# A change to a kernel

A Trainium2 kernel in Tile for eight cores. Each change is traced through the code before it is run; then its result is given, and at the end why.

## The inputs

From the reference program:

~~~python
kernel_name = 'mk_recurrent_d1_jaxref_r4_dbd21a'
_drawn_inputs = setup_float32
def setup_float32(seed: int=0):
    np.random.seed(seed)
    _w = jnp.asarray
    def _L0_attn_setup():
        import jax, jax.numpy as jnp
        import numpy as np
        K_FACTOR = 0.5
        key = jax.random.key(0)
        k1, k2, k3, k4 = jax.random.split(key, 4)
        B, S, H, I = (1, 512, 1024, 2752)
        x = jax.random.normal(k1, (B, S, H), dtype=jnp.float32)
        w_gate = jax.random.normal(k2, (I, H), dtype=jnp.float32) * 0.02
        w_up = jax.random.normal(k3, (I, H), dtype=jnp.float32) * 0.02
        w_down = jax.random.normal(k4, (H, I), dtype=jnp.float32) * 0.02
        return {'x': x, 'w_gate': w_gate, 'w_up': w_up, 'w_down': w_down}
    _L0_attn_in = _L0_attn_setup()
    def _L0_ffn_setup():
        import jax, jax.numpy as jnp
        import numpy as np
        D = 1024
        F = 2752
        B, S = (4, 512)
        key = jax.random.key(0)
        k_x, k_g, k_u, k_d = jax.random.split(key, 4)
        scale = 0.02
        return {'x': jax.random.normal(k_x, (B, S, D), dtype=jnp.float32), 'W_gate': jax.random.normal(k_g, (F, D), dtype=jnp.float32) * scale, 'W_up': jax.random.normal(k_u, (F, D), dtype=jnp.float32) * scale, 'W_down': jax.random.normal(k_d, (D, F), dtype=jnp.float32) * scale}
    _L0_ffn_in = _L0_ffn_setup()
    _d = {'L0_attn_x': _L0_attn_in['x'], 'L0_attn_w_gate': _L0_attn_in['w_gate'], 'L0_attn_w_up': _L0_attn_in['w_up'], 'L0_attn_w_down': _L0_attn_in['w_down'], 'L0_ffn_W_gate': _L0_ffn_in['W_gate'], 'L0_ffn_W_up': _L0_ffn_in['W_up'], 'L0_ffn_W_down': _L0_ffn_in['W_down']}
    _x0 = _d['L0_attn_x']
    _d['L0_attn_x'] = jax.random.normal(jax.random.fold_in(jax.random.key(0), 1), (4, 512, 1024), dtype=_x0.dtype)
    del _x0
    return _d
def setup_float32(seed=0):
    import zlib
    import numpy as np
    out = dict(_drawn_inputs(seed))
    spreads = {}
    factors = {}
    for name, (base, spread) in spreads.items():
        noise = np.random.default_rng([zlib.crc32(name.encode()), seed]).standard_normal(out[name].shape)
        drawn = base * np.exp(spread * noise) if base else spread * noise
        out[name] = jnp.asarray(drawn.astype(out[name].dtype))
    for name, factor in factors.items():
        out[name] = (out[name] * factor).astype(out[name].dtype)
    return out
def setup_inputs():
    return {k: jnp.asarray(v).astype(jnp.bfloat16) for k, v in setup_float32(0).items()}
~~~

## The kernel

This version passes the check below.

~~~python
import concourse.bass as bass
from concourse import mybir
from concourse.masks import make_identity
F32 = mybir.dt.float32
BF = mybir.dt.bfloat16
F16 = mybir.dt.float16
U16 = mybir.dt.uint16
A = mybir.AluOpType
AF = mybir.ActivationFunctionType
E = mybir.EngineType
ALL = ("core_a", "core_b", "hbm")
D = 1024
I = 2752
W = I // 8
KEEP = I - I // 2
NB = 22
NP = NB * 128
Q = I // 4
WIN = W - 32
LAST = Q - 32
PIECES = {
    0: ((0, 64), (64, 64), (128, 64), (192, 64), (256, 88)),
    1: ((0, 128), (128, 128), (256, 88)),
}
CHUNKS = ((0, 8), (8, 8), (16, 6))
ROUNDS = ((0, 0, D), (1, 0, 512), (1, 512, 256), (1, 768, 256))
RG = [list(range(8))]
MATS = ["L0_attn_w_gate", "L0_attn_w_up", "L0_ffn_W_gate", "L0_ffn_W_up", "L0_ffn_W_down", "L0_attn_w_down"]
def input_shard_spec():
    spec = {name: (ALL, None) for name in MATS if "W_gate" not in name and "W_up" not in name}
    spec["L0_attn_x"] = (("core_a", "core_b"), "hbm", None)
    return spec
def kernel(tc, ins, outs):
    nc = tc.nc
    x = ins["L0_attn_x"]
    out = outs[0]
    SYNC = mybir.DependencyInfo(mybir.DependencyClass.Sync, mybir.DependencyReason.DATA)
    with (
        tc.sbuf_pool(name="sb", bufs=1) as sb,
        tc.psum_pool(name="ps", bufs=1) as ps,
    ):
        ident = sb.tile([128, 128], BF, name="ident")
        make_identity(nc, ident[:])
        eps = sb.tile([128, 1], F32, name="eps")
        nc.vector.memset(eps[:], 1e-5)
        uniq = sb.tile([128, 1], F32, name="uniq")
        xs = sb.tile([128, 2, D], BF, name="xs")
        xnT = sb.tile([128, 8, 256], BF, name="xnT")
        hT = sb.tile([128, NB, 256], BF, name="hT")
        hTa = sb.tile([128, NB, 256], BF, name="hTa")
        sk = sb.tile([128, 4 * NP], BF, name="sk", tag="sk", bufs=1)
        s = [sk[:, t * NP:(t + 1) * NP] for t in range(2)]
        key = [sk[:, (2 + t) * NP:(3 + t) * NP].bitcast(F16) for t in range(2)]
        kb = [key[t].bitcast(U16) for t in range(2)]
        send_a = sb.tile([128, 2 * I + 6 * D], BF, name="send_a", tag="sendA", bufs=1)
        send_d = [sb.tile([128, NB * 128], BF, name=f"send_d{i}") for i in range(2)]
        nat = {}
        slots = {}
        last_tr = {}
        def by_rank(ap):
            return ap.rearrange("p (r f) -> p r f", r=8)
        def load_rows(m, a0, a1, engines=(nc.sync,), after=None):
            if m not in nat:
                nat[m] = sb.tile([128, 12 * 256], BF, name=f"nat{m}", tag="nat", bufs=2)
            w = ins[MATS[m]]
            for b in range(4):
                eng = engines[b * len(engines) // 4]
                part = nat[m][32 * b:32 * b + 32, :]
                cols = slice(256 * b, 256 * b + 256)
                if m == 5:
                    d_ = [eng.dma_start(out=part[:, 0:4 * Q].rearrange("i (a r k) -> i a r k", a=4, r=2)[:, :, r, :],
                                        in_=w[:, W * (4 * r + b):W * (4 * r + b + 1)].rearrange("(a i) k -> i a k", i=32))
                          for r in range(2)]
                elif m == 4:
                    d_ = [eng.dma_start(out=part[:, 0:4 * Q].rearrange("i (a k) -> i a k", a=4),
                                        in_=w[:, Q * b:Q * b + Q].rearrange("(a i) k -> i a k", i=32))]
                elif m >= 2:
                    wv = w[:, :].rearrange("(b k) d -> k b d", b=4)
                    d_ = []
                    for j in range(a0, a1):
                        o = part[:, j * D:(j + 1) * D].rearrange("i (b d) -> i b d", b=4)
                        d_.append(eng.dma_start(out=o, in_=wv[bass.ds(offs[j], 32), :, cols]))
                else:
                    v = part.rearrange("i (a d) -> i a d", a=12)
                    n = min(a1, 10)
                    d_ = [eng.dma_start(out=v[:, a0:n, :], in_=w[32 * a0:32 * n, cols].rearrange("(a i) d -> i a d", i=32))]
                    if a1 == 11:
                        d_.append(eng.dma_start(out=v[:, 10, :], in_=w[WIN:W, cols]))
                if after is not None:
                    for q in d_:
                        tc.add_manual_dep(q.ins, last_tr[after].ins.name, SYNC, reason="load order")
        def send_ap(m, i):
            if m >= 4:
                k0, n = CHUNKS[i]
                return send_d[m - 4][:, k0 * 128:(k0 + n) * 128]
            if m >= 2:
                o = 2 * I + ((m - 2) * 3 + i) * D
                return send_a[:, o:o + D]
            off, w = PIECES[m][i]
            return send_a[:, m * I + off * 8:m * I + (off + w) * 8]
        def turn(m, i):
            if m == 5:
                k0, n = CHUNKS[i]
                iv = nat[m][:, 0:4 * Q].rearrange("p (a r k) -> p r a k", a=4, r=2)
                ov = send_d[1][:].rearrange("p (c r a d) -> p r a c d", r=2, a=4, d=32)
                c0, c1 = k0 // 2, min((k0 + n) // 2, 10)
                for r in range(2):
                    last_tr[m, i] = nc.vector.transpose(
                        ov[:, r, :, c0:c1, :], iv[:, r, :, 32 * c0:32 * c1].rearrange("p a (c i) -> p a c i", i=32))
                    if i == 2:
                        last_tr[m, i] = nc.vector.transpose(ov[:, r, :, 10, :], iv[:, r, :, WIN:W])
                return
            if m == 4:
                k0, n = CHUNKS[i]
                iv = nat[m][:, 0:4 * Q].rearrange("p (a k) -> p a k", a=4)
                ov = send_d[0][:].rearrange("p (c a d) -> p a c d", a=4, d=32)
                nf = n if i < 2 else n - 1
                last_tr[m, i] = nc.vector.transpose(
                    ov[:, :, k0:k0 + nf, :], iv[:, :, 32 * k0:32 * (k0 + nf)].rearrange("p a (c i) -> p a c i", i=32))
                if i == 2:
                    nc.vector.transpose(ov[:, :, 21, :], iv[:, :, LAST:Q])
                    tail = send_d[0][:, 21 * 128:22 * 128]
                    last_tr[m, i] = nc.vector.tensor_scalar(tail, tail, uniq[:], None, A.mult)
                return
            if m >= 2:
                sv = send_ap(m, i).rearrange("p (c b i) -> p b c i", c=8, b=4)
                nv = nat[m][:, i * D:(i + 1) * D].rearrange("p (b c d) -> p b c d", b=4, c=8)
                last_tr[m, i] = nc.vector.transpose(sv, nv)
                return
            off, w = PIECES[m][i]
            sv = send_ap(m, i).rearrange("p (c f) -> p c f", c=8)
            nv = nat[m][:].rearrange("p (a c d) -> p a c d", a=12, d=32)
            nfull = w // 32
            a0 = off // 32
            last_tr[m, i] = nc.vector.transpose(sv[:, :, 0:32 * nfull].rearrange("p c (a i) -> p a c i", i=32), nv[:, a0:a0 + nfull])
            if w % 32:
                last_tr[m, i] = nc.vector.transpose(sv[:, :, w - 32:w], nv[:, 10])
        def slot_tile(name):
            return sb.tile([128, 8 * D], BF, name=name, tag="slot", bufs=6)
        def width(m, i):
            return CHUNKS[i][1] * 128 if m >= 4 else D
        def send_piece(cc, k, sem):
            inc = cc.remote_dma_broadcast_einops(slots[k], send_ap(*k), remote_sem=sem, repeat="R p f -> S p R f")
            cc.wait_inc(sem, inc, acquire=[slots[k]])
        def gather(m):
            tiles = [slot_tile(f"slot{m}_{i}") for i in range(3)]
            for i in range(3):
                slots[m, i] = by_rank(tiles[i][:, 0:8 * width(m, i)])
            with tc.collective(replica_groups=RG, shared_outs=[u[:] for u in tiles], sems=3) as cc:
                for i in range(3):
                    send_piece(cc, (m, i), cc.sems[i])
        hflat = hTa[:].rearrange("p a b -> p (a b)")
        dump = [hflat[:, t * NP:(t + 1) * NP] for t in range(2)]
        cand = sb.tile([128, 1], F32, name="cand")
        cnt = sb.tile([128, 1], F32, name="cnt")
        stp = sb.tile([128, 1], F32, name="stp")
        nb = sb.tile([128, 1], F32, name="nb")
        sm = sb.tile([128, 1], F32, name="sm")
        sg1 = sb.tile([128, 1], F32, name="sg1")
        thr = sb.tile([128, 2], F32, name="thr")
        half = sb.tile([128, 1], F32, name="half")
        its = [iter(range(15)), iter(range(15))]
        def constants():
            nc.vector.memset(cand[:], 16384.0)
            nc.vector.memset(nb[:], 0.5 - 16384.0)
            nc.vector.memset(half[:], 0.5 + NP - I)
            for v in s + kb:
                nc.gpsimd.memset(v[:, 10 * 256:NP].rearrange("p (r i) -> p r i", i=32)[:, :, 0:8], 0)
            nc.vector.memset(uniq[:], 1.0)
            for b in range(4):
                nc.vector.memset(uniq[32 * b:32 * b + 16, :], 0.0)
        def search_dve():
            it = next(its[0])
            step = 8192.0 / (1 << it)
            nc.vector.tensor_scalar(dump[0], kb[0], cand[:], None, A.is_ge, A.add, accum_out=cnt[:])
            if it < 14:
                nc.vector.tensor_scalar(stp[:], cnt[:], float(KEEP), 2 * step, A.is_ge, A.mult)
                nc.vector.scalar_tensor_tensor(cand[:], stp[:], -step, cand[:], A.add, A.add)
            else:
                nc.vector.tensor_scalar(stp[:], cnt[:], float(KEEP), -1.0, A.is_ge, A.add)
                nc.vector.tensor_tensor(thr[:, 0:1], stp[:], cand[:], A.add)
        def search_act():
            it = next(its[1])
            step = 8192.0 / (1 << it)
            nc.scalar.activation(dump[1], kb[1], AF.Sign, bias=nb[:], accum_out=sm[:])
            nc.scalar.activation(sg1[:], sm[:], AF.Sign, bias=half[:])
            if it < 14:
                nc.scalar.activation(nb[:], sg1[:], AF.Identity, bias=nb[:], scale=-step)
        def search_end():
            nc.vector.tensor_scalar(stp[:], sg1[:], 0.0, -0.5, A.is_gt, A.add)
            nc.vector.tensor_tensor(thr[:, 1:2], stp[:], nb[:], A.subtract)
        st = [sb.tile([128, 2, 6], F32, name=f"st{t}") for t in range(2)]
        mv = [sb.tile([128, 2], F32, name=f"mv{t}") for t in range(2)]
        rs = [sb.tile([128, 1], F32, name=f"rs{t}") for t in range(2)]
        xn = [sb.tile([128, D], BF, name=f"xn{t}", tag="xn", bufs=2) for t in range(2)]
        def ln_stats(t):
            for j in range(2):
                nc.vector.bn_stats(st[t][:, j, :], xs[:, t, j * 512:(j + 1) * 512])
            nc.vector.bn_aggr(mv[t][:], st[t][:].rearrange("p a b -> p (a b)"))
            nc.scalar.activation(rs[t][:], mv[t][:, 1:2], AF.Sqrt, bias=eps[:])
        def ln_apply(t):
            nc.vector.reciprocal(rs[t][:], rs[t][:])
            nc.vector.tensor_scalar(xn[t][:].rearrange("p (c b d) -> p b c d", b=4, d=32),
                                    xs[:, t, :].rearrange("p (b c d) -> p b c d", b=4, d=32),
                                    mv[t][:, 0:1], rs[t][:], A.subtract, A.mult)
        def x_transposes(t):
            p = ps.tile([128, 8, 128], BF, name="tpx", tag="tp", bufs=2)
            for c in range(8):
                nc.tensor.transpose(p[:, c, :], xn[t][:, c * 128:(c + 1) * 128], ident[:])
            dst = xnT[:, :, t * 128:(t + 1) * 128]
            if t == 0:
                nc.scalar.copy(dst.bitcast(F32), p[:].bitcast(F32))
            else:
                nc.vector.tensor_copy(dst, p[:])
        def warm(n):
            p = ps.tile([128, 512], F32, name="warm", tag="mm", bufs=6)
            for i in range(n):
                nc.tensor.matmul(p[:, 0:128], lhsT=ident[:], rhs=ident[:], start=True, stop=True)
        def nop():
            pass
        def hidden(m, i, mid=nop):
            off, w = PIECES[m][i]
            sv = slots[m, i].rearrange("p r (c f) -> p r c f", c=8)
            per = 512 // w
            for r0 in range(0, 8, per):
                r1 = min(8, r0 + per)
                n = (r1 - r0) * w
                for t in range(2):
                    p = ps.tile([128, 512], F32, name="mm", tag="mm", bufs=6)
                    for c in range(8):
                        if c == 4 and r0 == 0 and t == 0:
                            mid()
                        nc.tensor.matmul(p[:, 0:n], lhsT=xnT[:, c, t * 128:(t + 1) * 128],
                                         rhs=sv[:, r0:r1, c, :], start=(c == 0), stop=(c == 7))
                    pv = p[:, 0:n].rearrange("p (r f) -> p r f", f=w)
                    nf = w // 32
                    def parts(ap):
                        v = ap.rearrange("p (c r i) -> p r c i", r=8, i=32)
                        yield v[:, r0:r1, off // 32:off // 32 + nf, :], pv[:, :, 0:32 * nf].rearrange("p r (c i) -> p r c i", i=32)
                        if w % 32:
                            yield v[:, r0:r1, 10, 8:32], pv[:, :, 32 * nf:w]
                    if m == 0:
                        for o, v in parts(s[t]):
                            nc.scalar.activation(o, v, AF.Silu)
                        for o, v in parts(key[t]):
                            nc.scalar.activation(o, v, AF.Silu)
                    else:
                        for o, v in parts(s[t]):
                            nc.vector.tensor_tensor(o, v, o, A.mult)
                    fill()
        def magnitudes(t):
            nc.vector.tensor_scalar(kb[t], kb[t], 0x7FFF, None, A.bitwise_and)
        def ffn(m, i):
            k0, n = CHUNKS[i]
            for q in range(0, n, 2):
                p = ps.tile([128, 512], F32, name="mm", tag="mm", bufs=6)
                for r in range(2):
                    for c in range(8):
                        nc.tensor.matmul(p[:, r * 256:(r + 1) * 256], lhsT=slots[m, i][:, q + r, c * 128:(c + 1) * 128],
                                         rhs=xnT[:, c, :], start=(c == 0), stop=(c == 7))
                hv = hT[:, k0 + q:k0 + q + 2, :].rearrange("p a b -> p (a b)")
                if m == 2:
                    nc.scalar.activation(hv, p[:], AF.Silu)
                else:
                    nc.vector.tensor_tensor(hv, p[:], hv, A.mult)
                fill()
        def mask(t, i):
            c = slice(i * NP // 2, (i + 1) * NP // 2)
            nc.vector.scalar_tensor_tensor(s[t][:, c], kb[t][:, c], thr[:, t:t + 1], s[t][:, c], A.is_ge, A.mult)
        def mask_transposes(t):
            for q in range(0, NB, 8):
                n = min(8, NB - q)
                p = ps.tile([128, 8, 128], BF, name="tph", tag="tp", bufs=2)
                for k in range(q, q + n):
                    nc.tensor.transpose(p[:, k - q, :], s[t][:, k * 128:(k + 1) * 128], ident[:])
                nc.scalar.copy(hTa[:, q:q + n, t * 128:(t + 1) * 128].bitcast(F32), p[:, 0:n, :].bitcast(F32))
        S0, S1 = search_dve, search_act
        def T(m, i):
            return lambda: turn(m, i)
        def M(t, i):
            return lambda: mask(t, i)
        plan = {
            (0, 0): [T(0, 3), T(0, 4)], (0, 2): [T(1, 0)], (0, 4): [T(1, 1)], (0, 6): [T(1, 2)],
            (1, 0): [S1], (1, 1): [T(2, 0)], (1, 2): [S1, S0], (1, 3): [T(2, 1)], (1, 4): [S1], (1, 5): [T(2, 2)],
            (1, 6): [S1, S0], (1, 8): [S1, S0], (1, 10): [S1, S0], (1, 11): [T(3, 0)],
            (2, 0): [S1, T(3, 1)], (2, 1): [S0], (2, 2): [S1, T(3, 2)], (2, 3): [S0], (2, 4): [S1, S0], (2, 5): [S0],
            (2, 6): [S1, S0], (2, 7): [S0], (2, 8): [S1, S0], (2, 9): [S0], (2, 10): [S1],
            (3, 0): [S1, T(4, 0)], (3, 1): [T(4, 1)], (3, 2): [S1, T(4, 2)], (3, 3): [S0], (3, 4): [S1, S0], (3, 5): [S0],
            (3, 6): [M(0, 0)], (3, 7): [T(5, 0)], (3, 8): [M(0, 1), search_end], (3, 9): [T(5, 1)], (3, 10): [T(5, 2), M(1, 0), M(1, 1)],
        }
        place = [0, 0]
        def stage(m):
            place[:] = [m, 0]
        def fill():
            for call in plan.pop(tuple(place), []):
                call()
            place[1] += 1
        with tc.manual_schedule(engines={E.PE, E.DVE, E.Activation}):
            first = [slot_tile(f"first{u}") for u in range(6)]
            for i in range(5):
                slots[0, i] = by_rank(first[i // 2][:, 4096 * (i % 2):4096 * (i % 2) + 64 * PIECES[0][i][1]])
            for i in range(3):
                slots[1, i] = by_rank(first[3 + i][:, 0:64 * PIECES[1][i][1]])
            load_rows(0, 0, 2, engines=(nc.sync, nc.scalar))
            nc.sync.dma_start(out=xs[:, 0, :], in_=x[0, 0:128, :])
            nc.scalar.dma_start(out=xs[:, 1, :], in_=x[0, 128:256, :])
            load_rows(0, 2, 6)
            with tc.collective(replica_groups=RG, shared_outs=[u[:] for u in first], sems=8) as cc:
                warm(36)
                turn(0, 0)
                send_piece(cc, (0, 0), cc.sems[0])
                load_rows(0, 6, 11, after=(0, 0))
                ln_stats(0)
                turn(0, 1)
                send_piece(cc, (0, 1), cc.sems[1])
                ln_apply(0)
                x_transposes(0)
                warm(10)
                ln_stats(1)
                turn(0, 2)
                send_piece(cc, (0, 2), cc.sems[2])
                load_rows(1, 0, 11, after=(0, 2))
                ln_apply(1)
                constants()
                stage(0)
                hidden(0, 0, lambda: x_transposes(1))
                send_piece(cc, (0, 3), cc.sems[3])
                send_piece(cc, (0, 4), cc.sems[4])
                hidden(0, 1)
                pid = nc.sync.partition_id()
                p6 = pid % 6
                offs = [32 * pid, 32 * pid + 256, nc.s_assert_within(32 * p6 - 16 * (p6 // 5) + 512, 512, LAST)]
                send_piece(cc, (1, 0), cc.sems[5])
                load_rows(2, 0, 3, after=(1, 0))
                hidden(0, 2)
                send_piece(cc, (1, 1), cc.sems[6])
                hidden(0, 3)
                send_piece(cc, (1, 2), cc.sems[7])
                load_rows(3, 0, 3, after=(1, 2))
                hidden(0, 4)
            magnitudes(1)
            magnitudes(0)
            stage(1)
            hidden(1, 0)
            hidden(1, 1)
            gather(2)
            load_rows(4, 0, 4)
            hidden(1, 2)
            stage(2)
            ffn(2, 0)
            gather(3)
            load_rows(5, 0, 4)
            ffn(2, 1)
            ffn(2, 2)
            stage(3)
            ffn(3, 0)
            gather(4)
            ffn(3, 1)
            ffn(3, 2)
            gather(5)
            assert not plan
            g = {}
            o16 = [sb.tile([128, D], BF, name=f"o16_{t}", tag="xn", bufs=2) for t in range(2)]
            ov = out[:, :, :].rearrange("a b d -> (a b) d").rearrange("(r t p) d -> t p r d", t=2, p=128)
            def down(m, h, t, cs, wn):
                p = ps.tile([128, 512], F32, name="mm", tag="mm", bufs=6)
                for k in range(NB):
                    j = k // 8
                    wv = slots[m, j].rearrange("p r (b d) -> p r b d", d=128)[:, cs // 128:(cs + wn) // 128, k - 8 * j, :]
                    nc.tensor.matmul(p[:, 0:wn], lhsT=h[:, k, t * 128:(t + 1) * 128], rhs=wv, start=(k == 0), stop=(k == NB - 1))
                return p
            def ffn_down(t, cs, wn):
                p = down(4, hT, t, cs, wn)
                g[t, cs] = sb.tile([128, 512], F32, name=f"g{t}_{cs}", tag="g", bufs=3)
                nc.scalar.activation(g[t, cs][:, 0:wn], p[:, 0:wn], AF.Silu)
            def attn_down(t, cs, wn):
                p = down(5, hTa, t, cs, wn)
                hs = slice(cs, cs + wn)
                gv = g[t, cs // 512 * 512][:, cs % 512:cs % 512 + wn]
                nc.vector.tensor_tensor(gv, p[:, 0:wn], gv, A.mult)
                nc.vector.tensor_tensor(o16[t][:, hs], gv, xs[:, t, hs], A.add)
            recvs = {}
            def ship(cc, k):
                t, c0, wid = ROUNDS[k]
                recv = recvs[k]
                inc = cc.remote_dma_broadcast_einops(recv, o16[t][:, c0:c0 + wid], remote_sem=cc.sems[k], repeat="R p f -> S p R f")
                cc.wait_inc(cc.sems[k], inc, acquire=[recv])
                nc.sync.dma_start(out=ov[t][:, :, c0:c0 + wid], in_=recv)
            ffn_down(0, 0, 512)
            mask_transposes(0)
            ffn_down(0, 512, 512)
            mask_transposes(1)
            land = [sb.tile([128, 4 * NP], BF, name="land0", tag="sk", bufs=1),
                    sb.tile([128, 2 * I + 6 * D], BF, name="land1", tag="sendA", bufs=1)]
            used = [0, 0]
            for k, (t, c0, wid) in enumerate(ROUNDS):
                recvs[k] = by_rank(land[t][:, used[t]:used[t] + 8 * wid])
                used[t] += 8 * wid
            with tc.collective(replica_groups=RG, shared_outs=[land[0][:], land[1][:]], sems=len(ROUNDS)) as cc:
                attn_down(0, 0, 512)
                attn_down(0, 512, 512)
                ship(cc, 0)
                ffn_down(1, 0, 512)
                attn_down(1, 0, 512)
                ship(cc, 1)
                ffn_down(1, 512, 512)
                attn_down(1, 512, 256)
                ship(cc, 2)
                attn_down(1, 768, 256)
                ship(cc, 3)
~~~

## The check

Each version is built for the chip and then run in the instruction-level simulator with its race detector on. The run must end, and the outputs must be finite and agree with the reference within bounds. A version can fail by a data race, a semaphore race, a deadlock, NaN or inf, wrong values, a read of memory that it has not written, or a refusal by the build. The simulator fills memory that was never written with NaN and refuses most reads of bytes that still belong to an earlier tile. Tile gives a tile its slot at its first write; tiles of one tag take their slots in the order in which the code first writes them, while other ready work may be reordered; a deadlock over slots is found when the kernel is built.

## Change 1, to the kernel above

~~~diff
--- before.py
+++ after.py
@@ -19,8 +19,8 @@
 WIN = W - 32
 LAST = Q - 32
 PIECES = {
-    0: ((0, 64), (64, 64), (128, 64), (192, 64), (256, 88)),
-    1: ((0, 128), (128, 128), (256, 88)),
+    0: ((0, 32), (32, 32), (64, 64), (128, 64), (192, 64), (256, 88)),
+    1: ((0, 64), (64, 64), (128, 128), (256, 88)),
 }
 CHUNKS = ((0, 8), (8, 8), (16, 6))
 ROUNDS = ((0, 0, D), (1, 0, 512), (1, 512, 256), (1, 768, 256))
@@ -193,9 +193,10 @@
         mv = [sb.tile([128, 2], F32, name=f"mv{t}") for t in range(2)]
         rs = [sb.tile([128, 1], F32, name=f"rs{t}") for t in range(2)]
         xn = [sb.tile([128, D], BF, name=f"xn{t}", tag="xn", bufs=2) for t in range(2)]
-        def ln_stats(t):
-            for j in range(2):
-                nc.vector.bn_stats(st[t][:, j, :], xs[:, t, j * 512:(j + 1) * 512])
+        def ln_stats(t, j):
+            nc.vector.bn_stats(st[t][:, j, :], xs[:, t, j * 512:(j + 1) * 512])
+            if j == 0:
+                return
             nc.vector.bn_aggr(mv[t][:], st[t][:].rearrange("p a b -> p (a b)"))
             nc.scalar.activation(rs[t][:], mv[t][:, 1:2], AF.Sqrt, bias=eps[:])
         def ln_apply(t):
@@ -218,18 +219,16 @@
                 nc.tensor.matmul(p[:, 0:128], lhsT=ident[:], rhs=ident[:], start=True, stop=True)
         def nop():
             pass
-        def hidden(m, i, mid=nop):
+        def hidden(m, i, ts=(0, 1)):
             off, w = PIECES[m][i]
             sv = slots[m, i].rearrange("p r (c f) -> p r c f", c=8)
-            per = 512 // w
+            per = min(8, 512 // w)
             for r0 in range(0, 8, per):
                 r1 = min(8, r0 + per)
                 n = (r1 - r0) * w
-                for t in range(2):
+                for t in ts:
                     p = ps.tile([128, 512], F32, name="mm", tag="mm", bufs=6)
                     for c in range(8):
-                        if c == 4 and r0 == 0 and t == 0:
-                            mid()
                         nc.tensor.matmul(p[:, 0:n], lhsT=xnT[:, c, t * 128:(t + 1) * 128],
                                          rhs=sv[:, r0:r1, c, :], start=(c == 0), stop=(c == 7))
                     pv = p[:, 0:n].rearrange("p (r f) -> p r f", f=w)
@@ -280,7 +279,7 @@
         def M(t, i):
             return lambda: mask(t, i)
         plan = {
-            (0, 0): [T(0, 3), T(0, 4)], (0, 2): [T(1, 0)], (0, 4): [T(1, 1)], (0, 6): [T(1, 2)],
+            (0, 3): [T(0, 4)], (0, 4): [T(0, 5)], (0, 6): [T(1, 0)], (0, 7): [T(1, 1)], (0, 9): [T(1, 2)], (0, 11): [T(1, 3)],
             (1, 0): [S1], (1, 1): [T(2, 0)], (1, 2): [S1, S0], (1, 3): [T(2, 1)], (1, 4): [S1], (1, 5): [T(2, 2)],
             (1, 6): [S1, S0], (1, 8): [S1, S0], (1, 10): [S1, S0], (1, 11): [T(3, 0)],
             (2, 0): [S1, T(3, 1)], (2, 1): [S0], (2, 2): [S1, T(3, 2)], (2, 3): [S0], (2, 4): [S1, S0], (2, 5): [S0],
@@ -297,47 +296,56 @@
             place[1] += 1
         with tc.manual_schedule(engines={E.PE, E.DVE, E.Activation}):
             first = [slot_tile(f"first{u}") for u in range(6)]
-            for i in range(5):
-                slots[0, i] = by_rank(first[i // 2][:, 4096 * (i % 2):4096 * (i % 2) + 64 * PIECES[0][i][1]])
-            for i in range(3):
-                slots[1, i] = by_rank(first[3 + i][:, 0:64 * PIECES[1][i][1]])
-            load_rows(0, 0, 2, engines=(nc.sync, nc.scalar))
+            for m in range(2):
+                for i, (off, w) in enumerate(PIECES[m]):
+                    o = 64 * (off % 128)
+                    slots[m, i] = by_rank(first[3 * m + off // 128][:, o:o + 64 * w])
             nc.sync.dma_start(out=xs[:, 0, :], in_=x[0, 0:128, :])
-            nc.scalar.dma_start(out=xs[:, 1, :], in_=x[0, 128:256, :])
+            load_rows(0, 0, 2)
+            nc.sync.dma_start(out=xs[:, 1, :], in_=x[0, 128:256, :])
             load_rows(0, 2, 6)
-            with tc.collective(replica_groups=RG, shared_outs=[u[:] for u in first], sems=8) as cc:
+            with tc.collective(replica_groups=RG, shared_outs=[u[:] for u in first], sems=10) as cc:
                 warm(36)
+                ln_stats(0, 0)
                 turn(0, 0)
                 send_piece(cc, (0, 0), cc.sems[0])
-                load_rows(0, 6, 11, after=(0, 0))
-                ln_stats(0)
+                ln_stats(0, 1)
                 turn(0, 1)
                 send_piece(cc, (0, 1), cc.sems[1])
                 ln_apply(0)
                 x_transposes(0)
-                warm(10)
-                ln_stats(1)
+                warm(6)
+                ln_stats(1, 0)
+                ln_stats(1, 1)
                 turn(0, 2)
                 send_piece(cc, (0, 2), cc.sems[2])
-                load_rows(1, 0, 11, after=(0, 2))
+                load_rows(0, 6, 11, after=(0, 2))
                 ln_apply(1)
+                stage(0)
+                hidden(0, 0, (0,))
+                x_transposes(1)
+                turn(0, 3)
+                send_piece(cc, (0, 3), cc.sems[3])
                 constants()
-                stage(0)
-                hidden(0, 0, lambda: x_transposes(1))
-                send_piece(cc, (0, 3), cc.sems[3])
+                hidden(0, 1, (0,))
+                hidden(0, 0, (1,))
+                hidden(0, 1, (1,))
                 send_piece(cc, (0, 4), cc.sems[4])
-                hidden(0, 1)
+                load_rows(1, 0, 11, after=(0, 4))
+                hidden(0, 2)
+                send_piece(cc, (0, 5), cc.sems[5])
                 pid = nc.sync.partition_id()
                 p6 = pid % 6
                 offs = [32 * pid, 32 * pid + 256, nc.s_assert_within(32 * p6 - 16 * (p6 // 5) + 512, 512, LAST)]
-                send_piece(cc, (1, 0), cc.sems[5])
-                load_rows(2, 0, 3, after=(1, 0))
-                hidden(0, 2)
-                send_piece(cc, (1, 1), cc.sems[6])
                 hidden(0, 3)
-                send_piece(cc, (1, 2), cc.sems[7])
-                load_rows(3, 0, 3, after=(1, 2))
+                send_piece(cc, (1, 0), cc.sems[6])
+                load_rows(2, 0, 3, after=(1, 1))
+                send_piece(cc, (1, 1), cc.sems[7])
                 hidden(0, 4)
+                send_piece(cc, (1, 2), cc.sems[8])
+                hidden(0, 5)
+                send_piece(cc, (1, 3), cc.sems[9])
+                load_rows(3, 0, 3, after=(1, 3))
             magnitudes(1)
             magnitudes(0)
             stage(1)
@@ -346,6 +354,7 @@
             gather(2)
             load_rows(4, 0, 4)
             hidden(1, 2)
+            hidden(1, 3)
             stage(2)
             ffn(2, 0)
             gather(3)
~~~

### Trace

1. The diff, in order.
 - `PIECES` grows to six pieces for matrix 0 and four for matrix 1. It sets offsets and widths in `send_a`, the `slots` views, and the trip counts of `hidden`.
 - `ln_stats` takes `j`; only `j == 1` runs `bn_aggr` and the Sqrt.
 - `hidden` loses `mid`, gains `ts`, and caps `per` at 8. It touches the PSUM tag "mm" and the number of `fill()` calls.
 - The `plan` keys of stage 0 change; the keys of stages 1 to 3 are unchanged.
 - The `first` views use offset `64 * (off % 128)`. The order and queue of the first loads change; `sems` goes from 8 to 10.
 - The prologue is reordered: statistics, sends, `constants()`, `x_transposes(1)`, and the loads of matrices 0 to 3 with new `after` keys.
 - `hidden(1, 3)` is added after `hidden(1, 2)`.

2. Do the pieces tile `W = 344`? Matrix 0: 32+32+64+64+64+88 = 344. Matrix 1: 64+64+128+88 = 344. `send_ap` places piece (0,1) at 256..512, and the last piece ends at 344·8 = 2752 = `I`. Every offset is a multiple of 32, so `off // 32` in `turn` and `parts` is exact. The cover is complete.

3. Do the receive views overlap? Matrix 0: `first[0]` holds 0..2048, 2048..4096 and 4096..8192; `first[1]` holds two views of 4096; `first[2]` holds 5632. Matrix 1: `first[3]` holds two of 4096, `first[4]` holds 8192, `first[5]` holds 5632. A tile has 8·1024 = 8192 elements, so the views are disjoint and fit.

4. Is a PSUM output within a bank? With w=32, `per = min(8, 16) = 8` and n=256. With w=64, n=512; with w=128, per=4 and n=512; with w=88, per=5 and n=440 then 264. All are at most 512 fp32, one 2 KiB bank, which is the limit that the Trainium skill's PSUM page gives. Without the cap `sv[:, 0:8]` would still be right. Pools stay at 6 "mm" plus 2 "tp" banks.

5. Are the layer-norm halves and x ready? `ln_stats(0, 0)` and `ln_stats(0, 1)` both precede `ln_apply(0)`, and likewise for t=1 before `ln_apply(1)`. `hidden(0, 0, (0,))` reads only `xnT[:, c, 0:128]`, written by `x_transposes(0)`. The calls with `(1,)` come after `x_transposes(1)`. No read of `xnT` precedes its write.

6. Does the later `constants()` clobber anything? It runs after `hidden(0, 0, (0,))`, which wrote column block 0 of `s[0]` and `key[0]`. The memsets touch only `10 * 256:NP`, rows `0:8`, while block 10 of `hidden` writes `8:32`. `uniq` is first read in `turn(4, 2)`, and `cand`, `nb`, `half` in stage 1. Nothing is overwritten.

7. Stage 0 fills by hand. `hidden(0,0,(0,))` makes fill 0; `hidden(0,1,(0,))` fill 1; `hidden(0,0,(1,))` fill 2; `hidden(0,1,(1,))` fill 3, which runs T(0,4). `send_piece(cc, (0, 4), ...)` and `after=(0, 4)` come next, so both are served. `hidden(0,2)` makes 4 (T(0,5)) and 5; then (0,5) is sent. `hidden(0,3)` makes 6 (T(1,0)) and 7 (T(1,1)); then (1,0) is sent, the load of matrix 2 waits on (1,1), and (1,1) is sent. `hidden(0,4)` makes 8 and 9 (T(1,2)); (1,2) is sent. `hidden(0,5)` makes 10 to 13, with T(1,3) at 11; (1,3) is sent and the load of matrix 3 waits on it. Semaphores 0 to 9 are each used once. Pieces (0,0) to (0,3) are turned directly before their sends.

8. Are the rows of matrix 0 loaded before their turns? (0,0) and (0,1) need rows 0 and 1; (0,2) needs 2, 3; (0,3) needs 4, 5: the loads `0, 2` and `2, 6` cover them. (0,4) needs 6, 7 and (0,5) needs 8 to 10, from the load `6, 11` written before fill 3. Each read follows its DMA in program order.

9. Stage 1 fills, with the unchanged keys. `hidden(1,0)` has w=64, per=8, one r0 and two t: fills 0 and 1. `hidden(1,1)` has w=64: fills 2 and 3. `hidden(1,2)` has w=128: fills 4 to 7. `hidden(1,3)` has w=88: fills 8 to 11. The total is 12, so every key up to (1, 11) is popped and `assert not plan` holds.

10. Does `gather(2)` still follow its three turns? It is called after `hidden(1, 1)`. Formerly two pieces of 128 columns gave fills 0 to 7, so `(1, 5): [T(2, 2)]` had run. Now only fills 0 to 3 have run: `(1, 1): [T(2, 0)]` and `(1, 3): [T(2, 1)]`. T(2,2) comes at fill 5, inside `hidden(1, 2)`, after the gather in program order.

11. What does the third send read? In `gather`, `send_piece(cc, (2, 2), cc.sems[2])` uses `send_ap(2, 2)`: o = 2·2752 + 2·1024 = 7552, so columns 7552..8576 of `send_a`. Its writers: matrices 0 and 1 end at 5504, T(2,0) writes 5504..6528, T(2,1) 6528..7552. T(2,2) is the sole writer of 7552..8576 so far, and no memset covers `send_a`. Could a dependency pull T(2,2) forward? Dependencies come from the traced order, so the later transpose becomes a write after the send's read, and DVE is in the `manual_schedule` engines. The send reads bytes that nothing has written.

12. Do those bytes matter? `slots[2, 2]` receives them on every core, and `ffn(2, 2)` uses it as `lhsT` for hidden blocks 16 to 21. The simulator's NaN fill would run through `AF.Silu` into `hT` and the output.

13. Does `load_rows(4, 0, 4)` also hang? It now precedes T(2,2) in the code, and `nat4` takes the slot of `nat2` (tag "nat", bufs=2). Its DMAs wait for T(2,2), which needs the send of (2,2) and earlier DVE work, none of which needs `nat4`. The chain gather, T(2,2), release, load has no cycle in the printed lines; how the builder handles that late reader is not shown.

14. Later gathers: `ffn(2, 0)` makes fills 0 to 3, so T(3,0) at (1, 11), T(3,1) at (2, 0) and T(3,2) at (2, 2) precede `gather(3)`. T(4,0) to T(4,2) at (3, 0) to (3, 2) precede `gather(4)` after four fills. T(5,2) at (3, 10) precedes `gather(5)`. Only `gather(2)` lost its turn.

15. Weighing: prologue, space and bank checks close. The fault of steps 10 and 11 is fixed by program order, so it occurs on every schedule. The first event should be the send of piece (2,2) reading never-written `send_a`; NaN in the output would be its consequence if the read itself were not stopped. A slot deadlock at the build is a small residual possibility. The forecast is a failure by unwritten memory.

Verdict before the run: it reads memory that it has not written, or goes out of bounds (chance of passing: 3 in 100).

### Result

The version read memory that it had not written, or went out of bounds.

~~~text
concourse.bass_interp.WorkerFailure: Worker process crashed during simulation: 2 (exit code 1), 3 (exit code 1), 7 (exit code 1), 8 (exit code 1)
Worker 2 raised RuntimeError: Attempt to read data for sbuf tensor send_a_113 (id: 14) accessed memory that's uninitialized
(The other workers' errors are in this exception's `raised`, and on stderr.)
~~~

## Trying a fix

Steps 10 and 11 found it: `send_a_113` is `send_a`, and the uninitialized bytes are columns 7552..8576, sent by `gather(2)` before T(2,2) at fill 5. The repair restores eight fills before the gather by moving `hidden(1, 2)` ahead of it; the plan and the new pieces stay.

~~~diff
--- before.py
+++ after.py
@@ -352,7 +352,7 @@
             hidden(1, 0)
             hidden(1, 1)
+            hidden(1, 2)
             gather(2)
             load_rows(4, 0, 4)
-            hidden(1, 2)
             hidden(1, 3)
             stage(2)
~~~

With `hidden(1, 2)` first, fills 0 to 7 precede `gather(2)`, so T(2,0), T(2,1) and T(2,2) have written all three sources. `nat2` also has its last reader before the load of matrix 4. Fill totals, tiles and semaphore counts stay the same, and the later gathers keep their turns. The remaining risk is a race or a wrong value that the crash hid, in the reordered prologue or later; the traced order shows none. Chance of passing: 91 in 100.

The patched version passed the check.

The patch cures the fault: the check passed with T(2,2) written ahead of `gather(2)`, all pieces and prologue changes kept; the patched version was not run on a chip. Against the failing version, it gives up tracing the gather and the load of matrix 4 ahead of `hidden(1, 2)`; the passing kernel also had eight fills there. Moving T(2,2) to the key `(1, 3)` in `plan` is another place to mend, not run.

## Why change 1 failed

Tile takes dependencies in traced order: a read is tied only to writes traced before it, and a transpose traced later becomes a write after that read. The `plan` fixes the turns by fill number, while `gather(2)` is fixed by its line, so the widths in `PIECES` decide which comes first. Before the change, two pieces 128 wide made eight fills ahead of the gather, and that alone protected it. A chip would be harmed too: by the code, the cores would send whatever bytes lay there, and `ffn(2, 2)` would use them as weights (not run).

The trace in hindsight. The forecast was right, by the real cause. Steps 9 to 11 decided it. Step 12's path through `AF.Silu` was not run, since the read was stopped first. Step 13 left a slot deadlock open; the build reached simulation, so that doubt is settled for this version. In the patched version the load of matrix 4 is written after T(2,2).

To carry over. When a change alters piece widths in a kernel that hangs work on a fill counter, recount the fills before each send and check that every piece sent has been turned by then, either by a planned call among those fills or by a direct `turn` call traced before the send.
